# A change to a kernel

A Trainium2 kernel in raw Bass. Each change is traced through the code before it is run; then its result is given, and at the end why.

## The inputs

From the reference program:

~~~python
kernel_name = 'mk_macaron_d1_jaxref_r8_43d6f5'
~~~

The reference program's inputs, by name, type and shape:

~~~text
L0_attn_x: float32 [4, 1024, 256]
L0_attn_w_q: float32 [256, 256]
L0_attn_w_k: float32 [256, 256]
L0_attn_w_v: float32 [256, 256]
L0_attn_w_o: float32 [256, 256]
L0_attn_gate: float32 [1]
L0_attn_memories: float32 [4, 256, 256]
L0_attn_memory_norms: float32 [4, 256]
L0_ffn_w_gate: float32 [1024, 256]
L0_ffn_w_up: float32 [1024, 256]
L0_ffn_w_down: float32 [256, 1024]
~~~

## The kernel

This version passes the check below. Parts that the changes do not touch are left out, as marked.

~~~python
from contextlib import ExitStack
import concourse.bass as bass
from concourse import mybir
F32 = mybir.dt.float32
F32R = mybir.dt.float32r
BF16 = mybir.dt.bfloat16
ALU = mybir.AluOpType
ACT = mybir.ActivationFunctionType
AX = mybir.AxisListType
P = 128
B, S, D, F = 4, 1024, 256, 1024
HEADS, HD, MEM = 16, 16, 4
TOK = B * S
TILES = TOK // P
CT = 4
CW = CT * P
CHUNKS = TILES // CT
DK = D // P
# ... lines 19 to 21 left out
GROUPS, GH = 4, 4
BT = S // P
# ... lines 24 to 29 left out
RAW = 9
# ... lines 31 to 33 left out
class Tally:
    def __init__(self, sem, credit=0, step=1):
        self.sem, self.credit, self.step = sem, credit, step
    def after(self, i):
        return (i + (self.credit + 1)) * self.step
    def give(self, eng):
        if self.credit:
            eng.sem_inc(self.sem, self.credit * self.step)
# ... lines 42 to 78 left out
def timeline(next1, next2):
# ... lines 80 to 95 left out
    read, probs = [900, 1800], {0: 2500}
    while walk2 or units < len(walk1):
# ... lines 98 to 110 left out
        if units < len(walk1) and not early and (not walk2 or ring[-RING] <= t or ready > ring[-RING]):
            ahead, u = walk1[units]
            t = max(t, ring[-RING]) + CW * PE_COL + (PE_DIAG if UNITS[u][5] == 3 else 0)
# ... lines 114 to 116 left out
            units, dealt = units + 1, dealt + CW
            if units == min(NU - NU0 + RING, len(walk1)):
                walk2.insert(0, ("maxrows", 1, 1))
# ... lines 120 to 132 left out
        elif step[0] == "pv":
            t += 4 * QUADS[step[1]][2] * PE_COL + 60
            if step[1] in LAST_QUAD:
                act = max(act, t + HOP) + CW * ACT_COL + ACT_STEP
# ... lines 137 to 149 left out
RING_STEPS = ("scores1", "maxrows")
def numbered(groups, n):
    out = []
    for steps in groups:
        out.append([])
        for step, *a in steps:
# ... lines 156 to 161 left out
def count(turn_list):
    return sum(n is not None for steps in turn_list for _, _, n in steps)
PER_BATCH = count(turns(False))
_START = ([("scores1", 0, u) for u in range(NU0 + RING)] + [("maxrows", 0, 0)]
          + [("scores1", 0, u) for u in range(NU0 + RING, NU)] + [("scores1", 1, u) for u in range(RING)]
# ... lines 167 to 172 stand in the diff
    return next(k for k in range(n - 1, n - 2 * RING, -1) if ring_bank(k) == ring_bank(n))
def build(nc, x, wg, wu, wd, wq, wk, wv, wo, memT, norms, gate, out):
    ctx = ExitStack()
    with ctx:
        def sem(name):
            return ctx.enter_context(nc.semaphore(name))
# ... lines 179 to 186 left out
        q_parts = nc.dram_tensor("q_parts", [3, D, TOK], BF16, kind="Internal").ap()
        k_parts = nc.dram_tensor("k_parts", [3, D, TOK], BF16, kind="Internal").ap()
        v_dram = nc.dram_tensor("v_groups", [B, GROUPS, P, BT, GH * VW], F32, kind="Internal").ap()
        ones_dram = nc.dram_tensor("ones_rows", [ROWS - PARTS, GH * S], BF16, kind="Internal").ap()
        r_dram = nc.dram_tensor("o_sums", [B, HEADS, S], F32, kind="Internal").ap()
        o_dram = nc.dram_tensor("o_groups", [B, GROUPS, GH, 2, HD, S], F32, kind="Internal").ap()
        X = sb("X", [P, TILES, D])
        wgs, wus = pair("wg", [P, DK, F]), pair("wu", [P, DK, F])
        wds = pair("wd", [P, FK, D])
        wos = pair("wo", [P, DK, D])
        ident = sb("ident", [P, P])
        ident_b = sb("ident_b", [P, P], BF16)
        ones_b = sb("ones_b", [P, GH * S // P], BF16)
        mean_w = sb("mean_w", [P, P])
        xT = pair("xT", [P, DK, CW])
        xn = sb("xn", [P, CT, D])
# ... lines 203 to 210 left out
        with ExitStack() as att:
            mwo = pair("mwo", [P, DK, MEM * D], att)
            wqs, wks, wvs = (pair(n, [P, DK, D], att) for n in ("wq", "wk", "wv"))
            with ExitStack() as r:
                wqkvo_raw = sb("wqkvo_raw", [P, 4, DK, D], F32, r)
                memT_raw = sb("memT_raw", [P, MEM, DK, D], F32, r)
                wd_raw = sb("wd_raw", [P, FK, D], F32, r)
                with ExitStack() as r2:
                    wg_raw, wu_raw = sb("wg_raw", [P, DK, F], F32, r2), sb("wu_raw", [P, DK, F], F32, r2)
                memTs = pair("memTs", [P, MEM, DK, D], r)
            sig = pair("sig", [P, DK, S], att)
            xTp = pair("xTp", [P, DK, CW], att)
            elu = sb("elu", [P, DK, CW], F32, att)
            rest = sb("rest", [P, 2, CW], F32, att)
            part = [sb(f"part_{n}", [P, 2, CW], BF16, att) for n in "hml"]
# ... lines 226 to 240 left out
            coef = sb("coef", [P, BT, MEM], F32, att)
            silu = sb("silu", [P, 2, CW], F32, att)
            gT = pair("gT", [P, FK, CW], att)
        with ExitStack() as r:
# ... lines 245 to 258 left out
            PT = sb("PT", [P, 2 * GH, CW], F32, r)
# ... lines 260 to 264 left out
            mx_rest = sb("mx_rest", [CT * GH, 2, P], F32, r)
            mx_part = [sb(f"mx_{n}", [CT * GH, 2, P], BF16, r) for n in "hml"]
        big = [ctx.enter_context(nc.psum_tensor(f"big{i}", [P, 2 * CW], F32)) for i in range(2)]
        bank = [ctx.enter_context(nc.psum_tensor(f"bank{i}", [P, CW], F32)) for i in range(4)]
        def half(i):
            return big[i // 2][:, (i % 2) * CW:(i % 2 + 1) * CW]
# ... lines 271 to 287 left out
        class Ffn:
            def __init__(self, tag):
                self.second = tag == "2"
                self.g_ready, self.u_ready = Tally(sem("g_ready" + tag)), Tally(sem("u_ready" + tag))
                self.silu_done = Tally(sem("silu_done" + tag), 2)
                self.mul_done = Tally(sem("mul_done" + tag), 2)
                self.hi_done = Tally(sem("hi_done" + tag))
                self.lo_done = Tally(sem("lo_done" + tag), 2)
                self.gated = gated2 if self.second else silu
                self.d_ready = Tally(sem("d_ready" + tag), 1)
                self.x_done = Tally(sem("x_done" + tag), 2)
                if self.second:
                    self.o_in = Tally(sem("o_in_done"), 0, 16)
                    self.o_div = Tally(sem("o_div"))
                    self.oh, self.ol = Tally(sem("oh")), Tally(sem("ol"))
# ... lines 303 to 307 left out
        ffn1, ffn2 = Ffn("1"), Ffn("2")
        sp_hi, sp_lo, mwo_ready = sem("sp_hi"), sem("sp_lo"), Tally(sem("mwo_ready"))
        mwo_hi, mwo_lo = sem("mwo_hi"), Tally(sem("mwo_lo"), 2)
        gate_step = sem("gate_step")
        va_ones = sem("va_ones")
        qk_ready = Tally(sem("qk_ready"))
        ph_done, rest_done = Tally(sem("ph_done")), Tally(sem("rest_done"), 4)
        pm_done, pl_done = Tally(sem("pm_done")), Tally(sem("pl_done"), 4)
        part_out = [Tally(sem(f"part_out{o}"), 1, 48) for o in range(2)]
        min_done, qe_done = Tally(sem("min_done")), Tally(sem("qe_done"))
        sf_done, sh_done, sl_done = Tally(sem("sf_done"), 2), Tally(sem("sh_done")), Tally(sem("sl_done"), 2)
        v_ready, v_free = Tally(sem("v_ready")), Tally(sem("v_free"))
        va_out = [Tally(sem(f"va_out{t}"), 1, 16) for t in range(CT)]
        raw_ready, raw_step = Tally(sem("raw_ready")), sem("raw_step")
        rawT_done, raw_turned = Tally(sem("rawT_done")), Tally(sem("raw_turned"))
# ... lines 323 to 328 stand in the diff
        s_ready, ring_free = Tally(sem("s_ready")), Tally(sem("ring_free"))
        slots_ok, mx_done = sem("slots_ok"), Tally(sem("mx_done"))
        st_ready, p_done = Tally(sem("st_ready")), Tally(sem("p_done"), 2)
        masked, pv_done = Tally(sem("masked")), Tally(sem("pv_done"), 2)
        mT_ready = Tally(sem("mT_ready"), 1)
        mh_done = Tally(sem("mh_done"))
        mm_done, ml_done = Tally(sem("mm_done")), Tally(sem("ml_done"))
        mrow_in = [Tally(sem(f"mrow_in{i}"), 1, 16 * 3) for i in range(2)]
        o_out = Tally(sem("o_out"), 1)
        O_out = [Tally(sem(f"O_out{qc}"), 1, 16) for qc in range(2)]
        def apart(eng):
            eng.nop(nofuse=True)
        def dve_stats(dve, ln, n, chunk):
            if not first(n):
                dve.wait_ge(ln.mv_done, n * CT)
                dve.wait_ge(ln.ve_done, n)
                apart(dve)
            for t in range(CT):
                if first(n) and t % 2 == 0:
                    dve.wait_ge(x0_in[t // 2], 16)
                dve.bn_stats(ln.stats[:, t, :], X[:, chunk * CT + t, :]).then_inc(ln.st_done, 1)
            for t in range(CT):
                dve.wait_ge(ln.st_done, n * CT + (t + 1))
                apart(dve)
                dve.bn_aggr(ln.mv[:, t, :], ln.stats[:, t, :]).then_inc(ln.mv_done, 1)
        def pool_rstd(pool, ln, n):
# ... lines 355 to 357 left out
            apart(pool)
            pool.tensor_scalar(ln.veps[:, :], ln.mv[:, :, 1], LN_EPS, None, ALU.add).then_inc(ln.ve_done, 1)
# ... lines 360 to 363 left out
        def dve_norm(dve, ln, n, chunk):
# ... lines 365 to 367 left out
            for t in range(CT):
                dve.tensor_scalar(xn[:, t, :], X[:, chunk * CT + t, :], ln.mv[:, t, 0:1], ln.rstd[:, t:t + 1],
                                  ALU.subtract, ALU.mult).then_inc(ln.xn_done, 1)
        def pe_xT(pe, ln, n, at):
# ... lines 372 to 374 left out
            for k in range(DK):
                for t in range(CT):
                    last = pe.transpose(at[k][:, t * P:(t + 1) * P], xn[:, t, k * P:(k + 1) * P], ident[:, :])
# ... lines 378 to 395 left out
        def act_xT(act, ln, n, at):
            for k in range(DK):
                act.wait_ge(ln.xTr_done, n * DK + (k + 1))
                act.activation(ln.xT[0][:, k, :], at[k][:, :], ACT.Copy).then_inc(ln.xh_done, 1)
# ... lines 400 to 404 left out
        def products(pe, dst, w, x_, wi, xi, nk):
            n = 0
            for k in range(nk):
                for a, b in ((0, 0), (0, 1), (1, 0)):
                    last = pe.matmul(dst, wi(w[a], k), xi(x_[b], k), start=n == 0, stop=n == 3 * nk - 1)
                    n += 1
            return last
# ... lines 412 to 426 left out
        def pe_down(pe, f, c, t, dst):
# ... lines 428 to 433 left out
            last.then_inc(f.d_ready.sem, 1)
# ... lines 435 to 439 left out
        def pe_proj(pe, f, c):
            for t in range(CT):
# ... lines 442 to 444 left out
                products(pe, dst, oT, wos, lambda a, k: a[:, k, t * P:(t + 1) * P],
                         lambda a, k: a[:, k, :], DK).then_inc(f.d_ready.sem, 1)
# ... lines 447 to 454 left out
        def act_silu(act, f, c, j):
# ... lines 456 to 459 left out
            act.activation(silu[:, j % 2, :], up_bank(f, c, j)[0], ACT.Silu).then_inc(f.silu_done.sem, 1)
        def act_hi(act, f, c, j):
            act.wait_ge(f.mul_done.sem, f.mul_done.after(c * FK + j))
            if j == 0:
                act.wait_ge(f.d_ready.sem, f.d_ready.after(c * 2 * CT + (CT - 1) if f.second else c * CT - 1))
            act.activation(gT[0][:, j, :], f.gated[:, j % 2, :], ACT.Copy).then_inc(f.hi_done.sem, 1)
# ... lines 466 to 475 left out
        def act_proj(act, f, c):
            for k in range(DK):
                act.wait_ge(f.o_div.sem, f.o_div.after(c * DK + k))
                act.activation(oT[0][:, k, :], o_in[:, 0, k, :], ACT.Copy).then_inc(f.oh.sem, 1)
        def dve_proj_div(dve, f, c):
            dve.wait_ge(f.o_in.sem, f.o_in.after(c * 2 * HEADS + (2 * HEADS - 1)))
            for k in range(DK):
                dve.scalar_tensor_tensor(o_in[:, 0, k, :], o_in[:, 0, k, :], g_loc[:, 0:1], o_in[:, 1, k, :],
                                         ALU.mult, ALU.mult).then_inc(f.o_div.sem, 1)
# ... lines 485 to 492 left out
        def dve_residual(dve, f, chunk, i0, scale):
            for t in range(CT):
                dve.wait_ge(f.d_ready.sem, f.d_ready.after(i0 + t))
                dve.scalar_tensor_tensor(X[:, chunk * CT + t, :], proj_bank(chunk, t)[:, 0:D], scale,
                                         X[:, chunk * CT + t, :], ALU.mult, ALU.add).then_inc(f.x_done.sem, 1)
        def dve_mul(dve, f, c, j):
# ... lines 499 to 502 left out
            dve.tensor_tensor(f.gated[:, j % 2, :], silu[:, j % 2, :], up_bank(f, c, j)[1],
                              ALU.mult).then_inc(f.mul_done.sem, 1)
# ... lines 505 to 524 left out
        def dve_down(dve, f, c, ts):
            for t in ts:
                i = f.down_at(c) + t
                dve.wait_ge(f.d_ready.sem, f.d_ready.after(i))
                dve.scalar_tensor_tensor(X[:, c * CT + t, :], bank[2 + t % 2][:, 0:D], 0.5,
                                         X[:, c * CT + t, :], ALU.mult, ALU.add).then_inc(f.x_done.sem, 1)
# ... lines 531 to 539 left out
        LAST = CHUNKS - 1
        tail_bank = [half(i) for i in range(4)]
        main_bank = [bank[i][:, :] for i in range(4)]
        def qk_bank(k, o):
            at = (main_bank[2], tail_bank[2], tail_bank[2], tail_bank[3])
            return at[o] if k == LAST else main_bank[2 + o % 2]
        def xT_bank(k):
            return main_bank[0:2] if k == LAST else main_bank[2:4]
        def v_bank(k, t):
            at = (tail_bank[3], main_bank[2])[t // 2] if k == LAST else main_bank[t // 2]
            return at[:, (t % 2) * D:(t % 2 + 1) * D]
# ... lines 551 to 553 left out
            return tail_bank[1] if k == LAST else main_bank[0]
        def rel_bank(k):
            return tail_bank[0] if k == LAST else main_bank[1]
        def mem_bank(b, t):
            if (b, t) < (B - 2, CT):
                return main_bank[2:4] if t % CT == 1 else main_bank[0:2]
# ... lines 560 to 565 stand in the diff
        def ring_done(b, n):
            return ring_free.after(b * PER_BATCH + (n + len(START)))
        def max_rows(eng, b, g, i):
            G = b * GROUPS + g
            for s, done in enumerate((mh_done, mm_done, ml_done)):
                eng.wait_ge(done.sem, done.after(2 * G + i))
                dst = Q[g][PARTS + s:PARTS + s + 1, i, :, :].rearrange("o h (t q) -> o (h t) q", q=P)
                eng.dma_start(dst, mx_part[s][:, i, :]).then_inc(mrow_in[i].sem, 16)
        den_in, den_done, r_out = Tally(sem("den_in"), 0, 16), sem("den_done"), Tally(sem("r_out"), 0, 16)
        block = ctx.enter_context(nc.Block())
        @block.sync
        def _(sp):
            x_v = x.rearrange("(n p) d -> p n d", p=P)
            out_v = out.rearrange("(n p) d -> p n d", p=P)
            for i in range(2):
                tiles = slice(i * CT // 2, (i + 1) * CT // 2)
                sp.dma_start(X[:, tiles, :], x_v[:, tiles, :]).then_inc(x0_in[i], 16)
# ... lines 583 to 587 left out
            sp.dma_start(X[:, CT:2 * CT, :], x_v[:, CT:2 * CT, :]).then_inc(x1_in, 16)
# ... lines 589 to 596 left out
            for c in range(2, CHUNKS):
                sp.dma_start(X[:, c * CT:(c + 1) * CT, :], x_v[:, c * CT:(c + 1) * CT, :]).then_inc(xr_in, 16)
            for t in part_out + va_out + mrow_in:
                t.give(sp)
            def project_chunk(k):
                b, cc = k // 2, k % 2
                def parts(o, which=(0, 1, 2)):
                    dst = q_parts if o < DK else k_parts
                    for s in which:
                        done = (ph_done, pm_done, pl_done)[s]
                        sp.wait_ge(done.sem, done.after(k * 4 + o))
                        sp.dma_start(dst[s, (o % DK) * P:(o % DK + 1) * P, b * S + cc * CW:b * S + (cc + 1) * CW],
# ... lines 609 to 631 left out
            def load(b, g):
# ... lines 633 to 636 left out
                for i in range(6):
                    rows = slice(i * HD, (i + 1) * HD)
                    for qc in range(2):
                        sp.dma_start(Q[g][rows, qc, :, :], rows_of(q_parts, Q_ROWS[i], qc * CW, CW)).then_inc(done, 16)
# ... lines 641 to 649 left out
            sp.wait_ge(ffn1.d_ready.sem, ffn1.d_ready.after(CHUNKS * CT - 1))
# ... lines 651 to 661 left out
            for t in O_out:
                t.give(sp)
            def load_o(b, cc):
                sp.wait_ge(r_out.sem, r_out.after(b))
                for head in range(HEADS):
                    rows = slice(head % (HEADS // DK) * HD, (head % (HEADS // DK) + 1) * HD)
                    cols = slice(cc * CW, (cc + 1) * CW)
                    sp.dma_start(o_in[rows, 0, head // (HEADS // DK), :],
                                 o_dram[b, head // GH, head % GH, 0, :, cols]).then_inc(ffn2.o_in.sem, 16)
                    sp.dma_start(o_in[rows, 1, head // (HEADS // DK), :],
                                 r_dram[b, head, cols].partition_broadcast(HD)).then_inc(ffn2.o_in.sem, 16)
            def load_sums(b):
                for t in O_out:
                    sp.wait_ge(t.sem, t.after(b * GROUPS + GROUPS - 1))
                for head in range(HEADS):
                    n = P // HEADS
                    sp.dma_start(den[head * n:(head + 1) * n, :],
                                 o_dram[b, head // GH, head % GH, 1, 0, :].rearrange("(x q) -> x q", x=n)
# ... lines 680 to 684 left out
            def store_o(G, qc):
                sp.wait_ge(o_out.sem, o_out.after(2 * G + qc))
                sp.dma_start(o_dram[G // GROUPS, G % GROUPS, :, :, :, qc * CW:(qc + 1) * CW].rearrange(
                    "h r e q -> (h r e) q"), Osb[:, qc, :]).then_inc(O_out[qc].sem, 16)
            def core_turn(b, last=False):
                plan = turns(last)
                for g in range(GROUPS):
# ... lines 692 to 698 left out
                    if not (last and g == GROUPS - 1):
                        max_rows(sp, *after_groups(b, g, 1), 0)
# ... lines 701 to 704 left out
                    elif b and g == 1:
                        store_sums(b - 1)
                    store_o(G, 0)
                    if not (last and g == GROUPS - 1):
                        max_rows(sp, *after_groups(b, g, 1), 1)
# ... lines 710 to 716 stand in the diff
            for b in range(B):
                core_turn(b, b == B - 1)
            store_o(B * GROUPS - 1, 1)
            load_sums(B - 1)
            def ffn2_pair(b, last=False):
                for cc in range(2):
# ... lines 723 to 729 left out
                    for t in range(0, CT, n):
                        tiles = slice(c * CT + t, c * CT + t + n)
                        sp.wait_ge(ffn2.x_done.sem, ffn2.x_done.after(ffn2.down_at(c) + t + n - 1))
                        sp.dma_start(out_v[:, tiles, :], X[:, tiles, :]).then_inc(ffn2.stored, 16)
# ... lines 734 to 737 left out
        def _(pool):
# ... lines 739 to 748 left out
            for t in (ffn1.lo_done, ffn2.lo_done, pl_done, sl_done):
                t.give(pool)
            def part_lo(k, o):
                pool.wait_ge(pm_done.sem, pm_done.after(k * 4 + o))
                pool.wait_ge(part_out[o % 2].sem, part_out[o % 2].after(k * 2 + o // 2 - 1))
                apart(pool)
                pool.tensor_tensor(part[2][:, o % 2, :], rest[:, o % 2, :], part[1][:, o % 2, :],
                                   ALU.subtract).then_inc(pl_done.sem, 1)
            def sig_lo(k, o):
                cols = slice(k % 2 * CW, (k % 2 + 1) * CW)
                pool.wait_ge(sh_done.sem, sh_done.after(k * DK + o))
                pool.tensor_tensor(sig[1][:, o, cols], elu[:, o, :], sig[0][:, o, cols].bitcast(F32),
                                   ALU.subtract).then_inc(sl_done.sem, 1)
            for c in range(CHUNKS):
# ... lines 763 to 765 left out
                for j in range(FK):
                    if j < FK - 1:
                        pool_lo(pool, ffn1, c, j)
                    else:
                        pool.wait_ge(ffn1.lo_done.sem, ffn1.lo_done.after(c * FK + FK - 2))
                        pool.wait_ge(last_lo, c + 1)
                        pool.sem_inc(ffn1.lo_done.sem, 1)
# ... lines 773 to 787 left out
            pool.wait_ge(ffn1.d_ready.sem, ffn1.d_ready.after(CHUNKS * CT - 1))
# ... lines 789 to 791 left out
            pool.affine_select(out=mask[:, :, :], in_=mask[:, :, :], compare_op=ALU.is_ge, fill=MASKED, base=0,
                               pattern=[[0, GH], [-1, P]], channel_multiplier=1).then_inc(mask_ok, 1)
# ... lines 794 to 803 left out
            def core_maxrows(b, g, i, done):
                m = 2 * (b * GROUPS + g) + i
                pool.wait_ge(ring_free.sem, done)
                pool.wait_ge(mrow_in[i].sem, mrow_in[i].after(b * GROUPS + (g - 1)))
                apart(pool)
                pool.tensor_copy(mx_part[1][:, i, :], mx_rest[:, i, :]).then_inc(mm_done.sem, 1)
                pool.wait_ge(mm_done.sem, mm_done.after(m))
                pool.tensor_tensor(mx_part[2][:, i, :], mx_rest[:, i, :], mx_part[1][:, i, :],
                                   ALU.subtract).then_inc(ml_done.sem, 1)
            def causal(G, i, pair):
                if QUADS[i % NQ][3]:
                    pool.wait_ge(p_done.sem, p_done.after((G * NQ + i) * 2 + pair))
                    h0 = (i % 2) * GH + 2 * pair
                    diag = PT[:, h0:h0 + 2, 0:P]
                    apart(pool)
                    pool.affine_select(out=diag, in_=diag, compare_op=ALU.is_ge, fill=0.0, base=0,
                                       pattern=[[0, 2], [1, P]], channel_multiplier=-1).then_inc(masked.sem, 1)
            def core_turn(b, last=False):
                plan = turns(last)
                for g in range(GROUPS):
                    G = b * GROUPS + g
                    for step, a, n in plan[g]:
                        if step == "scores2":
                            causal(G, *a)
                        elif step == "maxrows":
# ... lines 829 to 837 stand in the diff
                core_turn(b, b == B - 1)
            for c in range(CHUNKS - 1):
                pool_ffn(pool, ffn2, c, c + (CHUNKS + 1))
            pool_ffn(pool, ffn2, CHUNKS - 1, None)
        @block.scalar
        def _(act):
            for t in (ffn1.silu_done, ffn2.silu_done):
                t.give(act)
            act.preload_act_table(ACT.Silu)
            def up_part(i):
                cols = slice(i * UW, (i + 1) * UW)
                for n, dst, src in (("wg", wgs, wg_raw), ("wu", wus, wu_raw)):
                    act.wait_ge(up_in[n][i], 16)
                    act.activation(dst[0][:, :, cols], src[:, :, cols], ACT.Copy).then_inc(up_hi, 1)
            def weights(j):
                if j < UP - 1:
                    up_part(j + 1)
                if j == 3:
                    act.wait_ge(w_in["wd"], 16)
                    for i in range(2):
                        rows = slice(i * FK // 2, (i + 1) * FK // 2)
                        act.activation(wds[0][:, rows, :], wd_raw[:, rows, :], ACT.Copy).then_inc(wd_hi, 1)
                if j == 4:
                    act.wait_ge(w_in["wqkvo"], 64)
                    act.activation(wos[0][:, :, :], wqkvo_raw[:, 3, :, :], ACT.Copy).then_inc(sp_hi, 1)
                    act.wait_ge(w_in["memT"], 16)
                    act.activation(memTs[0][:, :, :, :], memT_raw[:, :, :, :], ACT.Copy).then_inc(sp_hi, 1)
                if j >= 5:
                    act.activation((wqs, wks, wvs)[j - 5][0][:, :, :], wqkvo_raw[:, j - 5, :, :],
                                   ACT.Copy).then_inc(sp_hi, 1)
                if j == 7:
                    act.wait_ge(w_in["small"], 32)
                    act.activation(nrm[0][:, :, :], nrm_raw[:, :, :], ACT.Copy).then_inc(sp_hi, 1)
            def memories_wo(j):
                for i in (2 * j, 2 * j + 1):
                    act.wait_ge(mwo_ready.sem, mwo_ready.after(i))
                    act.activation(mwo[0][:, i // MEM, (i % MEM) * D:(i % MEM + 1) * D], main_bank[i % 2][:, 0:D],
                                   ACT.Copy).then_inc(mwo_hi, 1)
            def high(k, o):
                act.wait_ge(qk_ready.sem, qk_ready.after(k * 4 + o))
                act.wait_ge(part_out[o % 2].sem, part_out[o % 2].after(k * 2 + o // 2 - 1))
                act.activation(part[0][:, o % 2, :], qk_bank(k, o), ACT.Copy).then_inc(ph_done.sem, 1)
            def middle(k, o):
                act.wait_ge(rest_done.sem, rest_done.after(k * 4 + o))
                act.activation(part[1][:, o % 2, :], rest[:, o % 2, :], ACT.Copy).then_inc(pm_done.sem, 1)
# ... lines 883 to 885 left out
            def sig_hi(k, o):
                if k == LAST:
                    act.wait_ge(am_ready.sem, am_ready.after(((B - 2) * BT + BT - 1) * 2 + 1))
                act.wait_ge(sf_done.sem, sf_done.after(k * DK + o))
                act.activation(sig[0][:, o, k % 2 * CW:(k % 2 + 1) * CW], elu[:, o, :],
                               ACT.Copy).then_inc(sh_done.sem, 1)
# ... lines 892 to 905 left out
            def values(k, ts):
                for t in ts:
# ... lines 908 to 914 left out
                    act.activation(va[:, t % VA, :, 0:HD], v_bank(k, t).rearrange("p (h e) -> p h e", h=HEADS),
                                   ACT.Copy).then_inc(v_free.sem, 1)
            def norms_T(k):
                act.wait_ge(raw_ready.sem, raw_ready.after(k))
                act.activation(rawT_sb[:, :], raw_bank(k)[0:MEM, :], ACT.Copy,
# ... lines 920 to 926 left out
            for c in range(CHUNKS):
                k = c - 1
                for j in range(FK):
                    act_silu(act, ffn1, c, j)
                    if j:
                        act_hi(act, ffn1, c, j - 1)
# ... lines 933 to 947 left out
                act_hi(act, ffn1, c, FK - 1)
# ... lines 949 to 954 left out
                if c == 0:
                    act.activation(gate_e[:, :], gate_sb[:, :], ACT.Exp, scale=-1.0).then_inc(gate_step, 1)
                if k >= 0 and k % 2:
                    memory_softmax(k // 2)
            act_xT(act, ln_p, LAST, xT_bank(LAST))
            queries(LAST)
            values(LAST, range(CT))
# ... lines 962 to 967 stand in the diff
                w = QUADS[i % NQ][2]
                if pair == 0:
                    act.wait_ge(pv_done.sem, pv_done.after(G * NQ + i - 2))
                act.wait_ge(st_ready.sem, st_ready.after((G * NQ + i) * 2 + pair))
                st = big[pair][:, :].rearrange("p (h q) -> p h q", h=2)
                h0 = (i % 2) * GH + 2 * pair
                act.activation(PT[:, h0:h0 + 2, 0:w], st[:, :, 0:w], ACT.Exp, scale=SCALE).then_inc(p_done.sem, 1)
            def core_turn(b, last=False):
                plan = turns(last)
                for g in range(GROUPS):
                    G = b * GROUPS + g
                    for step, a, n in plan[g]:
# ... lines 980 to 982 left out
                            act_proj(act, ffn2, 0)
                        elif step == "begin" and a[0] == 3:
                            act_xT(act, ln_f, CHUNKS, bank)
                        elif step == "pv" and a[0] in LAST_QUAD:
                            qc = LAST_QUAD.index(a[0])
# ... lines 988 to 996 stand in the diff
                core_turn(b, b == B - 1)
            act.preload_act_table(ACT.Silu)
            for c in range(CHUNKS - 1):
                act_ffn(act, ffn2, c, c + (CHUNKS + 1))
            act_ffn(act, ffn2, CHUNKS - 1, None)
        @block.vector
        def _(dve):
            for f in (ffn1, ffn2):
                f.mul_done.give(dve)
                f.x_done.give(dve)
# ... lines 1007 to 1039 left out
            def memories_wo(j):
                for i in (2 * j, 2 * j + 1):
                    dve.wait_ge(mwo_hi, i + 1)
                    at = (slice(None), i // MEM, slice((i % MEM) * D, (i % MEM + 1) * D))
                    dve.tensor_tensor(mwo[1][at], main_bank[i % 2][:, 0:D], mwo[0][at].bitcast(F32),
                                      ALU.subtract).then_inc(mwo_lo.sem, 1)
            def gates():
                dve.wait_ge(gate_step, 1)
                dve.tensor_scalar(gate_d[:, :], gate_e[:, :], 1.0, None, ALU.add).then_inc(gate_step, 1)
# ... lines 1049 to 1051 left out
                dve.tensor_scalar(g_loc[:, :], g_mem[:, :], -1.0, 1.0, ALU.mult, ALU.add).then_inc(gate_step, 1)
                dve.wait_ge(gate_step, 4)
            for t in (mwo_lo, rest_done, sf_done, am_done):
                t.give(dve)
            def residual_stats(c, t):
                dve.wait_ge(ffn1.d_ready.sem, ffn1.d_ready.after(c * CT + t))
                tile = X[:, c * CT + t, :]
                dve.scalar_tensor_tensor(tile, down_bank(t), 0.5, tile, ALU.mult, ALU.add).then_inc(ffn1.x_done.sem, 1)
# ... lines 1060 to 1062 left out
                dve.wait_ge(ffn1.x_done.sem, ffn1.x_done.after(c * CT + t))
# ... lines 1064 to 1075 left out
            def q_min(k, o):
                dve.wait_ge(ph_done.sem, ph_done.after(k * 4 + o))
                dve.wait_ge(sl_done.sem, sl_done.after(k * DK + (o - DK)))
                apart(dve)
                dve.tensor_scalar(elu[:, o, :], qk_bank(k, o), 0.0, None, ALU.min).then_inc(min_done.sem, 1)
            def q_elu(k, o):
                dve.wait_ge(qe_done.sem, qe_done.after(k * DK + o))
                dve.scalar_tensor_tensor(elu[:, o, :], qk_bank(k, o), 0.0, elu[:, o, :], ALU.max,
                                         ALU.add).then_inc(sf_done.sem, 1)
# ... lines 1085 to 1091 left out
            def raw_clip(k):
                at = RAW * (k // 2)
                dve.wait_ge(raw_turned.sem, raw_turned.after(k))
                dve.tensor_scalar(rawc[:, k % 2 * CT:(k % 2 + 1) * CT, :],
                                  turned_bank(k)[:, 0:CT * MEM].rearrange("p (t m) -> p t m", m=MEM),
                                  MEM_EPS, None, ALU.max).then_inc(raw_step, 1)
                if k % 2:
                    dve.wait_ge(raw_step, at + 4)
                    dve.reciprocal(rinv[:, :, :], rawc[:, :, :]).then_inc(raw_step, 1)
            def raw_sums(k):
                at = RAW * (k // 2)
                dve.wait_ge(rawT_done.sem, rawT_done.after(k))
                dve.tensor_tensor(total[:, :], sums[:, 0:1], sums[:, 1:2], ALU.add).then_inc(raw_step, 1)
                dve.wait_ge(raw_step, at + 2)
                apart(dve)
                dve.tensor_scalar(sums_d[:, :], ident[0:MEM, 0:MEM], total[:, 0:1], None,
                                  ALU.mult).then_inc(raw_step, 1)
            def relevance(b):
                dve.wait_ge(rel_ready.sem, rel_ready.after(b))
                dve.tensor_copy(rel[:, :], rel_bank(2 * b + 1)[:, 0:MEM]).then_inc(raw_step, 1)
                dve.wait_ge(raw_step, b * RAW + 6)
                dve.tensor_reduce(rmax[:, :], rel[:, :], AX.X, ALU.max, negate=True).then_inc(rmax_done.sem, 1)
            def memory_weights(b):
                dve.wait_ge(rexp_done.sem, rexp_done.after(b))
                dve.reciprocal(rnorm[:, :], rsum[:, :]).then_inc(raw_step, 1)
                dve.wait_ge(raw_step, b * RAW + 7)
                dve.tensor_scalar(wmem[:, :], rexp[:, :], rnorm[:, 0:1], g_mem[:, 0:1], ALU.mult,
                                  ALU.mult).then_inc(raw_step, 1)
                dve.wait_ge(raw_step, b * RAW + 8)
                dve.tensor_tensor(coef[:, :, :], rinv[:, :, :], wmem[:, :].unsqueeze(1).broadcast_to([P, BT, MEM]),
                                  ALU.mult).then_inc(raw_step, 1)
                dve.wait_ge(raw_step, b * RAW + 9)
            def memory_add(b, t):
                at = mem_bank(b, t)
                for m in range(MEM):
                    if m % 2 == 0:
                        dve.wait_ge(am_ready.sem, am_ready.after((b * BT + t) * 2 + m // 2))
                    tile = X[:, b * BT + t, :]
                    last = dve.scalar_tensor_tensor(tile, at[m // 2][:, m % 2 * D:(m % 2 + 1) * D],
                                                    coef[:, t, m:m + 1], tile, ALU.mult, ALU.add)
                    if m % 2:
                        last.then_inc(am_done.sem, 1)
                        if m < MEM - 1:
                            dve.wait_ge(am_done.sem, am_done.after((b * BT + t) * 2))
# ... lines 1136 to 1141 stand in the diff
            dve_xT(dve, ln_f, 0, bank)
            for c in range(CHUNKS):
                k = c - 1
                for j in range(FK):
                    dve_mul(dve, ffn1, c, j)
# ... lines 1147 to 1156 left out
                    if c >= 3 and j < CT:
                        memory_add((c - 3) // 2, (c - 3) % 2 * CT + j)
# ... lines 1159 to 1172 left out
                dve.wait_ge(ffn1.hi_done.sem, ffn1.hi_done.after(c * FK + FK - 1))
                dve.tensor_tensor(gT[1][:, FK - 1, :], ffn1.gated[:, (FK - 1) % 2, :], gT[0][:, FK - 1, :].bitcast(F32),
# ... lines 1175 to 1187 left out
            def row_max(b, g, u, n, done):
# ... lines 1189 to 1193 left out
                if masked_by_dve(G, u):
                    for j in range(GH):
                        last = dve.tensor_tensor_reduce(s[:, j, :], s[:, j, :], mask_f[:, :], 1.0, -3.0e38,
                                                        ALU.add, ALU.max,
# ... lines 1198 to 1202 left out
                if u in (NU0 - 1, NU - 1):
# ... lines 1204 to 1208 left out
                    dve.tensor_reduce(rmx[:, g % 2, cols], part_mx[:, g % 2, cols, :], AX.X,
                                      ALU.max).then_inc(mx_done.sem, 1)
            def core_maxrows(b, g, i, n):
                m = 2 * (b * GROUPS + g) + i
                s = ring_at[ring_bank(n)][0:MX, 0:P]
                dve.wait_ge(mrow_in[i].sem, mrow_in[i].after(b * GROUPS + (g - 1)))
                dve.wait_ge(mT_ready.sem, mT_ready.after(m))
                apart(dve)
                dve.tensor_scalar(mx_part[0][:, i, :], s, -1.0, None, ALU.mult).then_inc(mh_done.sem, 1)
                dve.wait_ge(mh_done.sem, mh_done.after(m))
                dve.scalar_tensor_tensor(mx_rest[:, i, :], s, -1.0, mx_part[0][:, i, :], ALU.mult,
                                         ALU.subtract).then_inc(ring_free.sem, 1)
            def core_turn(b, last=False):
                plan = turns(last)
                for g in range(GROUPS):
                    if b and g == 1:
                        dve_sums(dve, b - 1)
                    for step, a, n in plan[g]:
                        if step == "scores1":
                            row_max(*after_groups(b, g, a[0]), a[1], n, ring_done(b, n))
                        elif step == "maxrows":
                            core_maxrows(*after_groups(b, g, a[0]), a[1], n)
# ... lines 1231 to 1241 left out
            def start(steps):
                for step, a, n in steps:
                    if step == "scores1":
                        row_max(0, *a, n, ring_done(0, n))
                    else:
                        core_maxrows(0, *a, n)
            dve.wait_ge(ffn1.d_ready.sem, ffn1.d_ready.after(CHUNKS * CT - 1))
# ... lines 1249 to 1251 left out
            memory_add(B - 2, CT)
            memory_add(B - 2, CT + 1)
            dve_xT(dve, ln_p, LAST, xT_bank(LAST))
            memory_add(B - 2, CT + 2)
            queries(LAST)
            start(START[:EARLY])
            memory_add(B - 2, CT + 3)
            start(START[EARLY:2 * EARLY])
            low(LAST, 2)
            low(LAST, 3)
            start(START[2 * EARLY:3 * EARLY])
            raw_sums(LAST)
            raw_clip(LAST)
            relevance(B - 1)
# ... lines 1266 to 1275 stand in the diff
                dve_ffn(dve, ffn2, c, c + (CHUNKS + 1), c + 1)
            dve_ffn(dve, ffn2, CHUNKS - 1, None, None)
        @block.tensor
        def _(pe):
            pe.wait_ge(consts, 4)
            for f in (ffn1, ffn2):
                f.d_ready.give(pe)
# ... lines 1283 to 1285 left out
            def memories_wo(j):
                pe.wait_ge(sp_lo, 3)
                for i in (2 * j, 2 * j + 1):
                    dk, m = i // MEM, i % MEM
                    pe.wait_ge(mwo_lo.sem, mwo_lo.after(i - 2))
                    products(pe, main_bank[i % 2][:, 0:D], memTs, wos,
                             lambda a, k: a[:, m, k, dk * P:(dk + 1) * P],
                             lambda a, k: a[:, k, :], DK).then_inc(mwo_ready.sem, 1)
            def project(k, o):
                w = wqs if o < DK else wks
                products(pe, qk_bank(k, o), w, xTp, lambda a, kk: a[:, kk, (o % DK) * P:(o % DK + 1) * P],
# ... lines 1297 to 1304 left out
            def values(k):
                for t in range(CT):
# ... lines 1307 to 1309 left out
                    products(pe, v_bank(k, t), xTp, wvs, lambda a, kk: a[:, kk, t * P:(t + 1) * P],
                             lambda a, kk: a[:, kk, :], DK).then_inc(v_ready.sem, 1)
            def norms_T(k):
# ... lines 1313 to 1315 left out
                products(pe, raw_bank(k)[0:MEM, :], nrm, sig, lambda a, kk: a[:, kk, :],
                         lambda a, kk: a[:, kk, k % 2 * CW:(k % 2 + 1) * CW], DK).then_inc(raw_ready.sem, 1)
            def norms_turned(k):
                pe.wait_ge(rawT_done.sem, rawT_done.after(k))
                apart(pe)
# ... lines 1321 to 1324 left out
            def norms_mean(k):
                pe.wait_ge(raw_step, k // 2 * RAW + 3)
                pe.matmul(rel_bank(k)[:, 0:MEM], mean_w[0:MEM, :], sums_d[:, :], start=True,
                          stop=True).then_inc(rel_ready.sem, 1)
            def memory_tile(b, t):
                at = mem_bank(b, t)
# ... lines 1331 to 1336 stand in the diff
            for c in range(CHUNKS):
                k = c - 1
                if c:
                    pe.wait_ge(ln_f.xl_done, (c + 1) * DK)
                mb, m0 = (c - 3) // 2, (c - 3) % 2 * CT
                for j in range(FK):
# ... lines 1343 to 1346 left out
                    else:
                        pe_up(pe, ffn1, c, j)
                    if j == 0 and k > 0:
                        pe.wait_ge(raw_step, ((k - 1) // 2) * RAW + (6 if k % 2 == 0 else 1))
                    if j == 1 and c:
                        pe.wait_ge(ffn1.x_done.sem, ffn1.x_done.after(c * CT - 1))
                    if k == 0 and j < CT:
                        memories_wo(j)
                    if c >= 3:
                        if j == 0:
                            memory_tile(mb, m0)
                        elif j == 1:
                            memory_tile(mb, m0 + 1)
                        elif j == 2:
                            added(mb, m0)
                            memory_tile(mb, m0 + 2)
                        elif j == 3:
                            added(mb, m0 + 1)
                    if k >= 0 and j == 3:
                        pe_xT(pe, ln_p, k, xT_bank(k))
                        if c >= 3:
                            added(mb, m0 + 2)
                            memory_tile(mb, m0 + 3)
# ... lines 1370 to 1391 left out
                for t in range(CT):
                    if t >= 2:
                        pe.wait_ge(ffn1.x_done.sem, ffn1.x_done.after(c * CT + t - 2))
# ... lines 1395 to 1397 left out
                    pe_down(pe, ffn1, c, t, down_bank(t))
# ... lines 1399 to 1404 left out
            def tail(start):
                pe.wait_ge(ffn1.silu_done.sem, ffn1.silu_done.after(CHUNKS * FK - 1))
                pe.wait_ge(ffn1.mul_done.sem, ffn1.mul_done.after(CHUNKS * FK - 1))
                memory_tile(B - 2, CT)
                memory_tile(B - 2, CT + 1)
                pe.wait_ge(raw_step, (B - 1) * RAW + 1)
                pe_xT(pe, ln_p, LAST, xT_bank(LAST))
                added(B - 2, CT)
                memory_tile(B - 2, CT + 2)
# ... lines 1414 to 1416 left out
                memory_tile(B - 2, CT + 3)
                pe.wait_ge(mask_ok, 2)
                start(START[:EARLY])
                values(LAST)
                start(START[EARLY:2 * EARLY])
# ... lines 1422 to 1426 left out
                start(START[2 * EARLY:3 * EARLY])
# ... lines 1428 to 1430 left out
                norms_mean(LAST)
                start(START[3 * EARLY:4 * EARLY])
                pe.wait_ge(rest_done.sem, rest_done.after(LAST * 4 + 3))
                for t in range(BT):
                    if t == 1:
# ... lines 1436 to 1443 stand in the diff
                if ring_before(n) >= -len(START):
                    pe.wait_ge(ring_free.sem, ring_done(b, ring_before(n)))
                return ring_at[ring_bank(n)]
            def scores1(b, g, u, s):
                qt, h0, nh, kt, nk, _ = UNITS[u]
# ... lines 1449 to 1460 left out
            def scores2(b, g, i, pair):
# ... lines 1462 to 1470 left out
                for j in range(2):
                    h = 2 * pair + j
                    last = pe.matmul(big[pair][:, j * CW:j * CW + w], K[g][0:ROWS, h, kb * P:(kb + 1) * P],
                                     Q[g][0:ROWS, qc, h, CW - w:CW], start=True, stop=True)
                last.then_inc(st_ready.sem, 1)
            def pv(b, g, i):
# ... lines 1477 to 1484 left out
                for h in range(GH):
                    last = pe.matmul(bank[2][h * VW:(h + 1) * VW, CW - w:CW], Vg[g][:, kb, h * VW:(h + 1) * VW],
                                     PT[:, (i % 2) * GH + h, 0:w], start=i in FIRST_QUAD, stop=i in LAST_QUAD)
                last.then_inc(pv_done.sem, 1)
            def core_maxrows(b, g, i, s):
                pe.wait_ge(mx_done.sem, mx_done.after(2 * (b * GROUPS + g) + i))
                pe.transpose(s[0:MX, 0:P], rmx[:, g % 2, i * MX:(i + 1) * MX], ident[:, :]).then_inc(mT_ready.sem, 1)
            def core_turn(b, last=False):
                plan = turns(last)
                for g in range(GROUPS):
                    for step, a, n in plan[g]:
# ... lines 1496 to 1502 left out
                        elif step == "maxrows":
                            s = next_bank(b, n)
                            core_maxrows(*after_groups(b, g, a[0]), a[1], s)
                        elif step == "begin":
                            if a[0] == 1:
                                pe.wait_ge(ring_free.sem, ring_done(b, count(plan) - 1))
# ... lines 1509 to 1514 left out
            def start(steps):
                for step, a, n in steps:
                    s = next_bank(0, n)
                    if step == "scores1":
                        scores1(0, *a, s)
# ... lines 1520 to 1527 stand in the diff
                core_turn(b, b == B - 1)
            pe.wait_ge(p_done.sem, p_done.after(2 * B * GROUPS * NQ - 1))
            pe.wait_ge(o_out.sem, o_out.after(2 * B * GROUPS - 1))
            for c in range(CHUNKS - 1):
                pe.wait_ge(ln_f.xl_done, c * DK + (CHUNKS + 1) * DK)
# ... lines 1533 to 1536 left out
def kernel(L0_attn_x, L0_attn_w_q, L0_attn_w_k, L0_attn_w_v, L0_attn_w_o, L0_attn_gate, L0_attn_memories,
# ... lines 1538 to 1545 left out
    data = dict(
        x=np.asarray(L0_attn_x).reshape(TOK, D),
# ... lines 1548 to 1551 left out
        memT=mem.reshape(DK, P, MEM, D).transpose(1, 2, 0, 3),
# ... lines 1553 to 1561 left out
    args.append(nc.dram_tensor("out_0", (TOK, D), F32, kind="ExternalOutput").ap())
    build(nc, *args)
    r = run_bass_kernel_spmd(nc, [arrays], core_ids=[0])
    return r.results[0]["out_0"].reshape(B, S, D)
~~~

## The check

Each version is built for the chip and then run in the instruction-level simulator with its race detector on. The run must end, and the outputs must be finite and agree with the reference within bounds. A version can fail by a data race, a semaphore race, a deadlock, NaN or inf, wrong values, a read of memory that it has not written, or a refusal by the build. The simulator fills memory that was never written with NaN and refuses most reads of bytes that still belong to an earlier tile.

## Change 1, to the kernel above

~~~diff
--- before.py
+++ after.py
@@ -167,6 +167,10 @@
           + [("maxrows", 0, 1)] + [("scores1", 1, u) for u in range(RING, NU0)])
 EARLY = 3
 START = numbered([_START], -len(_START))[0]
+def beside_half(t, hf):
+    at = 4 * EARLY + (2 * t + hf) * 2
+    return START[at:at + 2]
+REST = START[4 * EARLY + 4 * BT:]
 def ring_bank(n):
     return (n if n >= 0 else n + PER_BATCH) % RING
 def ring_before(n):
@@ -323,6 +327,7 @@
         rel_ready, rexp_done, rmax_done = Tally(sem("rel_ready")), Tally(sem("rexp_done")), Tally(sem("rmax_done"))
         am_ready, am_done = Tally(sem("am_ready")), Tally(sem("am_done"), 2)
         am_step = sem("am_step")
+        scaled_done, sum_step, sum_done = Tally(sem("scaled_done")), sem("sum_step"), Tally(sem("sum_done"), 2)
         stack_in = [Tally(sem(f"stack_in{g}"), 0, 16 * 19) for g in range(GROUPS)]
         k_ones = [sem(f"k_ones{g}") for g in range(GROUPS)]
         ones_ok, ones_out = sem("ones_ok"), sem("ones_out")
@@ -560,6 +565,8 @@
             if b == B - 2:
                 return tail_bank[2:4] if t == CT + 1 else tail_bank[0:2]
             return tail_bank[2 - 2 * (t % 2):4 - 2 * (t % 2)]
+        def scaled(t, m):
+            return silu[:, t % 2, m % 2 * D:(m % 2 + 1) * D]
         def down_bank(t):
             return main_bank[3 - t % 2][:, 0:D]
         ring_at = [bank[0], bank[1], bank[3]]
@@ -710,7 +717,8 @@
                     else:
                         sp.wait_ge(ffn2.ol.sem, ffn2.ol.after(DK - 1))
                         load_o(0, 1)
-            sp.wait_ge(am_done.sem, am_done.after(2 * B * BT - 1))
+            max_rows(sp, 0, 0, 0)
+            sp.wait_ge(am_ready.sem, am_ready.after(2 * B * BT - 1))
             load(0, 2)
             ones_rows(2)
             ones_rows(3)
@@ -829,9 +837,25 @@
                             core_maxrows(*after_groups(b, g, a[0]), a[1], ring_done(b, n))
                         elif step == "begin" and a[0] == 2:
                             pool_rstd(pool, ln_f, CHUNKS)
-            for step, a, n in START:
-                if step == "maxrows":
-                    core_maxrows(0, *a, ring_done(0, n))
+            def memory_sum(t):
+                tile = X[:, (B - 1) * BT + t, :]
+                pool.wait_ge(am_done.sem, am_done.after(((B - 1) * BT + t) * 2 + 1))
+                pool.wait_ge(scaled_done.sem, scaled_done.after(2 * t + 1))
+                apart(pool)
+                pool.tensor_tensor(tile, tile, scaled(t, 2), ALU.add).then_inc(sum_step, 1)
+                pool.wait_ge(sum_step, t + 1)
+                pool.tensor_tensor(tile, tile, scaled(t, 3), ALU.add).then_inc(sum_done.sem, 1)
+            def start(steps):
+                for step, a, n in steps:
+                    if step == "maxrows":
+                        core_maxrows(0, *a, ring_done(0, n))
+            sum_done.give(pool)
+            start(START[:4 * EARLY])
+            for t in range(BT):
+                memory_sum(t)
+                start(beside_half(t, 0))
+                start(beside_half(t, 1))
+            start(REST)
             causal(0, 0, 0)
             causal(0, 0, 1)
             for b in range(B):
@@ -962,6 +986,16 @@
             keys(LAST)
             norms_T(LAST)
             memory_softmax(B - 1)
+            def memory_scale(t):
+                act.wait_ge(am_ready.sem, am_ready.after(((B - 1) * BT + t) * 2 + 1))
+                act.wait_ge(sum_done.sem, sum_done.after(t - 2))
+                for m in (2, 3):
+                    act.activation(scaled(t, m), mem_bank(B - 1, t)[1][:, m % 2 * D:(m % 2 + 1) * D], ACT.Copy,
+                                   scale=coef[:, t, m:m + 1]).then_inc(scaled_done.sem, 1)
+            act.wait_ge(ffn1.d_ready.sem, ffn1.d_ready.after(CHUNKS * CT - 1))
+            act.wait_ge(raw_step, B * RAW)
+            for t in range(BT):
+                memory_scale(t)
             p_done.give(act)
             o_out.give(act)
             def exps(G, i, pair):
@@ -988,9 +1022,8 @@
                             act.wait_ge(pv_done.sem, pv_done.after(G * NQ + a[0]))
                             act.wait_ge(O_out[qc].sem, O_out[qc].after(G - 1))
                             act.activation(Osb[:, qc, :], bank[2][:, :], ACT.Copy).then_inc(o_out.sem, 1)
-            max_rows(act, 0, 0, 0)
             max_rows(act, 0, 0, 1)
-            act.wait_ge(am_done.sem, am_done.after(2 * B * BT - 1))
+            act.wait_ge(sum_done.sem, sum_done.after(BT - 1))
             exps(0, 0, 0)
             exps(0, 0, 1)
             for b in range(B):
@@ -1136,6 +1169,15 @@
                     else:
                         last.then_inc(am_step, 1)
                         dve.wait_ge(am_step, (b * BT + t) * 2 + (m // 2 + 1))
+            def memory_add_half(t):
+                at = mem_bank(B - 1, t)[0]
+                tile = X[:, (B - 1) * BT + t, :]
+                dve.wait_ge(am_ready.sem, am_ready.after(((B - 1) * BT + t) * 2))
+                dve.scalar_tensor_tensor(tile, at[:, 0:D], coef[:, t, 0:1], tile, ALU.mult,
+                                         ALU.add).then_inc(am_step, 1)
+                dve.wait_ge(am_step, (B - 1) * BT * 2 + t + 1)
+                dve.scalar_tensor_tensor(tile, at[:, D:2 * D], coef[:, t, 1:2], tile, ALU.mult,
+                                         ALU.add).then_inc(am_done.sem, 2)
             dve_stats(dve, ln_f, 0, 0)
             dve_norm(dve, ln_f, 0, 0)
             up_part(0)
@@ -1266,10 +1308,12 @@
             start(START[3 * EARLY:4 * EARLY])
             memory_weights(B - 1)
             for t in range(BT):
-                memory_add(B - 1, t)
-                start(START[(4 + t) * EARLY:(5 + t) * EARLY])
-            start(START[(4 + BT) * EARLY:])
+                memory_add_half(t)
+                start(beside_half(t, 0))
+                start(beside_half(t, 1))
+            start(REST)
             dve.wait_ge(mask_f_ok, 2)
+            dve.wait_ge(sum_done.sem, sum_done.after(BT - 1))
             for b in range(B):
                 core_turn(b, b == B - 1)
             for c in range(CHUNKS - 1):
@@ -1331,6 +1375,9 @@
                 for hf in range(2):
                     products(pe, at[hf], sig, mwo, lambda a, k: a[:, k, t * P:(t + 1) * P],
                              lambda a, k: a[:, k, hf * CW:(hf + 1) * CW], DK).then_inc(am_ready.sem, 1)
+            def memory_half(t, hf):
+                products(pe, mem_bank(B - 1, t)[hf], sig, mwo, lambda a, k: a[:, k, t * P:(t + 1) * P],
+                         lambda a, k: a[:, k, hf * CW:(hf + 1) * CW], DK).then_inc(am_ready.sem, 1)
             def added(b, t):
                 pe.wait_ge(am_done.sem, am_done.after((b * BT + t) * 2 + 1))
             pe_first_xT(pe)
@@ -1436,8 +1483,12 @@
                         pe.wait_ge(raw_step, B * RAW - 3)
                     elif t > 1:
                         added(B - 1, t - 2)
-                    memory_tile(B - 1, t)
-                    start(START[(4 + t) * EARLY:(5 + t) * EARLY])
+                    memory_half(t, 0)
+                    start(beside_half(t, 0))
+                    if t > 1:
+                        pe.wait_ge(scaled_done.sem, scaled_done.after(2 * (t - 2) + 1))
+                    memory_half(t, 1)
+                    start(beside_half(t, 1))
             pv_done.give(pe)
             mT_ready.give(pe)
             def next_bank(b, n):
@@ -1520,8 +1571,9 @@
                     else:
                         core_maxrows(0, *a, s)
             tail(start)
+            start(REST)
             pe.wait_ge(am_done.sem, am_done.after(2 * B * BT - 1))
-            start(START[(4 + BT) * EARLY:])
+            pe.wait_ge(scaled_done.sem, scaled_done.after(2 * BT - 1))
             scores2(0, 0, 0, 0)
             scores2(0, 0, 0, 1)
             for b in range(B):
~~~

### Trace

1. Hunks in order.
- `beside_half`, `REST`: new slices of `START`.
- New semaphores `scaled_done` (credit 0), `sum_step`, `sum_done` (credit 2).
- `scaled(t, m)`: views of `silu`, slot `t % 2`, column half `m % 2`.
- sync: `max_rows(sp, 0, 0, 0)` is added; the wait before `load(0, 2)` moves from `am_done` to `am_ready`.
- gpsimd: `memory_sum`, and the START walk is cut into pieces.
- scalar: `memory_scale` writes `silu` from PSUM; `max_rows(act, 0, 0, 0)` goes; the last wait becomes `sum_done`.
- vector: `memory_add_half` (m = 0, 1), new START slices, a final `sum_done` wait.
- tensor: `memory_half`, a `scaled_done` wait, `REST` before the last `am_done` wait, and one more `scaled_done` wait.

2. START coverage. `4 * EARLY` = 12. `beside_half(0,0)` is START[12:14], `beside_half(0,1)` is [14:16], `beside_half(3,1)` is [26:28], and `beside_half(7,1)` is [42:44]. `REST` starts at 12 + 32 = 44. Nothing is skipped or repeated, and a shorter START only gives empty slices. PE, DVE and Pool walk the same sequence.

3. `am_step` and `am_done` on DVE. `memory_add` gives two `am_step` per tile. Chunks 3 to 7 cover 20 tiles and the tail covers tiles 4 to 7 of batch B-2, so 24 tiles give 48 = `(B - 1) * BT * 2`. `memory_add_half(0)` waits for 49, (3) for 52, (7) for 56, each met by its own first instruction. `am_done` has credit 2, so `after(2*idx+1)` = 2*idx+4. Each new tile adds 2 in one increment: tile 24 goes from 50 to 52, and 2*24+4 = 52. The last wait, `after(63)` = 66 = 2 + 64, is met. No remaining wait asks for an odd value in batch B-1. The DVE read-after-write on the X tile is covered by the `am_step` wait.

4. PSUM halves. For even t `mem_bank(3, t)` is halves 2 and 3; for odd t, halves 0 and 1. DVE reads only `[0]`, ACT only `[1]`, so the two readers are in different banks. Does PE overwrite a half still being read? At t=2, `memory_half(2, 0)` follows `added(B - 1, 0)`, after DVE's reads. `memory_half(2, 1)` follows `scaled_done.after(1)` = 2, after both ACT reads of tile 0. At t=7 the waits are for tile 5, with `scaled_done` at 12. For t=0 and t=1 the old waits on `rest_done` and `raw_step` 33 still precede both halves. `scores2` follows `scaled_done.after(15)` = 16 and all of `am_done`, so both `big` tensors are drained.

5. Scalar operands. `coef[:, t, m:m+1]` is a [P, 1] SBUF scale. The Trainium skill's ScalarE page allows scale as a per-partition pointer, with fp32 compute, and an ACTIVATE may read PSUM and write SBUF. Its warning about a function absent from the table does not bite, as Copy is a filler in every set. Is `coef` complete? ACT waits `raw_step` >= 36 = `B * RAW`, which the last instruction of `memory_weights(B - 1)` brings; relevance reaches 33, then 34, 35 and 36. ACT runs `memory_softmax(B - 1)` first, so DVE is not starved of `rexp_done`.

6. Scratch slots. `scaled(t, 2)` and `scaled(t, 3)` are columns 0:256 and 256:512 of slot t%2. `sum_done.after(t-2)` = t+1. At t=0 and t=1 this needs 1 and 2, from the credit; at t=2 it needs 3, which is tile 0 summed; at t=7 it needs 8, which is tile 5 summed. Pool waits `scaled_done` 2t+2 before reading. ffn1's use of `silu`, including as `f.gated`, ends before its last down product; ACT waits `ffn1.d_ready` for chunk 7 tile 3.

7. X tile. DVE finishes m=0, 1, then Pool adds m=2. `sum_step` >= t+1 orders the m=3 add after it, and `sum_done` reports the end. The skill's GPSIMD page warns of cores not ordering each other; these are own-partition operations with a wait anyway. The operands are SBUF only, as Pool requires. DVE waits `sum_done.after(7)` = 10 = 2 + 8 before `core_turn`, so later X readers on DVE see the sums. The additions keep their order in fp32, so at most rounding changes.

8. Deadlock. PE at tile t needs `scaled_done` of t-2; ACT at t-2 needs `sum_done` of t-4. Pool reaches `memory_sum(t-4)` after the START pieces of tile t-5. A "maxrows" there waits `ring_free` from DVE, which needs PE's piece of tile t-5, already issued before PE reached t. DVE's piece of t follows `memory_add_half(t)`, which needs only `memory_half(t, 0)`, issued before PE's piece. PE's `ring_before` waits look back to earlier DVE steps. Every edge goes backwards.

9. `max_rows` moved to sync. It waits for the first increments of `mh_done`, `mm_done` and `ml_done`, which come from START's first maxrows, at index `NU0 + RING`. SP held there delays `load(0, 2)`, but START has only groups 0 and 1. Whether their loads stand before this point is in left-out lines; the old SP wait stood there until the final `am_done`, while START's first slices already ran beside the tiles, so group 0's load precedes it, and group 1's likely does too. The credit in `mrow_in[0]` is given by SP much earlier. Three DMAs give the 48 per group. The second half, on ACT, follows all `memory_scale` calls, which do not depend on it.

10. Aliased SBUF. `silu` and `coef` are in `att`, and the stacks and `PT` sit in a later scope over the same addresses. `silu` was dead between ffn1 and ffn2 and is now live until the last sum. Does anything in the early phase lie on it? `PT` is first written after ACT's `sum_done.after(BT - 1)`, so it closes. `load(0, 2)` now follows only `am_ready`: PE has finished with `sig` and `mwo`, but DVE and ACT may still read `coef`, and Pool `silu`. The stacks of groups 0 and 1 and the max buffers are live during the tiles. `mwo` 16384, the three weight pairs 12288 and `sig` 16384 put 45056 bytes first; `xTp` 8192, `elu` 4096, `rest` 4096 and `part` 6144 reach 67584, with `coef` and `silu` further still. Stacks 2 and 3 would take 32768 bytes, which fits over the front part that `am_ready` protects. The placing lines are left out, so no overlap is shown.

11. Weighing. The counts, banks, slots and wait graph all close. The riskiest new access is the ACT write and Pool read of `silu` across aliased memory; the printed closings are `act.wait_ge(sum_done.sem, sum_done.after(t - 2))` for reuse and the `sum_done.after(BT - 1)` wait before `PT`. The residual risk is a race or overwrite with stacks placed over `silu` or `coef`, which no printed line shows. The forecast is a pass.

Verdict before the run: it passes the check (chance of passing: 68 in 100).

### Result

The version passed the check.

## Why change 1 passed

A near version read memory that it had not written, or went out of bounds:

~~~text
RuntimeError: Attempt to read data for sbuf tensor coef (id: 75) accessed memory that's potentially conflicting with
  - PT (line 184, 
~~~

From that version to this one:

~~~diff
--- before.py
+++ after.py
@@ -328,5 +328,5 @@
         am_ready, am_done = Tally(sem("am_ready")), Tally(sem("am_done"), 2)
         am_step = sem("am_step")
-        scaled_done, sum_step, sum_done = Tally(sem("scaled_done")), sem("sum_step"), Tally(sem("sum_done"), 4)
+        scaled_done, sum_step, sum_done = Tally(sem("scaled_done")), sem("sum_step"), Tally(sem("sum_done"), 2)
         stack_in = [Tally(sem(f"stack_in{g}"), 0, 16 * 19) for g in range(GROUPS)]
         k_ones = [sem(f"k_ones{g}") for g in range(GROUPS)]
@@ -567,5 +567,5 @@
             return tail_bank[2 - 2 * (t % 2):4 - 2 * (t % 2)]
         def scaled(t, m):
-            return PT[:, GH + t % 4, m % 2 * D:(m % 2 + 1) * D]
+            return silu[:, t % 2, m % 2 * D:(m % 2 + 1) * D]
         def down_bank(t):
             return main_bank[3 - t % 2][:, 0:D]
@@ -989,5 +989,5 @@
             def memory_scale(t):
                 act.wait_ge(am_ready.sem, am_ready.after(((B - 1) * BT + t) * 2 + 1))
-                act.wait_ge(sum_done.sem, sum_done.after(t - 4))
+                act.wait_ge(sum_done.sem, sum_done.after(t - 2))
                 for m in (2, 3):
                     act.activation(scaled(t, m), mem_bank(B - 1, t)[1][:, m % 2 * D:(m % 2 + 1) * D], ACT.Copy,
~~~

The riskiest point is where `scaled(t, m)` puts its scratch while `coef` is still being read. The near version used `PT[:, GH + t % 4, ...]`. Its message says a read of `coef` touched memory "potentially conflicting with" `PT`, so the two share addresses. The printed scopes agree: `coef` is in `att`, and `PT` is in the later `r`. ACT wrote `PT` during the tiles, while `coef[:, t, ...]` was still needed by DVE and ACT. The message does not say which of those reads failed.

The passing version returns `silu[:, t % 2, ...]`. `silu` is allocated in the same `att` as `coef`, so both can be live together. With two slots instead of four, the credit is 2 and the wait `sum_done.after(t - 2)`: value t+1, so tile 2 needs 3, which is tile 0 summed.

`PT` is first written by `exps(0, 0, 0)`, after `act.wait_ge(sum_done.sem, sum_done.after(BT - 1))`, value 10 = 2 + 8. Pool gives its last increment only after `am_done` and `scaled_done` of tile 7, so every `coef` read has ended by then.

The deciding rule comes from the message: memory shared by two scopes may not be written under one name while the other is still read. On a chip the near version would likely take overwritten coefficients; that is not run.

The trace in hindsight. The forecast was right. Step 10 decided it: it names `silu` and `coef` under a later scope and closes the `PT` overlap with `sum_done.after(BT - 1)`. Step 6 closes the two slots; its t+1 and the values 1, 2, 3 and 8 recount correctly. Step 10 rests on a guess about where the stacks lie: its 32768 bytes are the Q and K stacks only and leave out `Vg`, whose width `VW` is not printed, and the placing lines are left out. Step 9 infers that the loads of groups 0 and 1 come earlier. The pass settles both doubts for the simulator: no stack overlap with live `silu` or `coef` was reported, and no stall.

To carry over. When a change adds scratch in an existing buffer, check that the buffer does not share addresses with operands still being read in that phase, and that the slot count, semaphore credit and reuse wait agree.
